# A change to a kernel

A Trainium2 kernel in raw Bass. Each change is traced through the code before it is run; then its result is given, and at the end why.

## The inputs

From the reference program:

~~~python
kernel_name = 'mk_seq_postln_d2_jaxref_r8_17c5dd'
~~~

The reference program's inputs, by name, type and shape:

~~~text
L0_attn_x: float32 [4, 512, 128]
L0_attn_Wq: float32 [128, 128]
L0_attn_bq: float32 [128]
L0_attn_Wk: float32 [128, 32]
L0_attn_bk: float32 [32]
L0_attn_Wv: float32 [128, 32]
L0_attn_bv: float32 [32]
L0_attn_ln_g: float32 [128]
L0_attn_ln_b: float32 [128]
L0_attn_Wo: float32 [128, 128]
L0_attn_bo: float32 [128]
L0_ffn_gate_w: float32 [8, 128]
L0_ffn_w1: float32 [8, 128, 704]
L0_ffn_w2: float32 [8, 704, 128]
L0_ffn_w3: float32 [8, 128, 704]
L1_attn_Wq: float32 [128, 64]
L1_attn_Wk: float32 [128, 64]
L1_attn_Wv: float32 [128, 128]
L1_ffn_W1: float32 [128, 512]
L1_ffn_b1: float32 [512]
L1_ffn_quantum_phases: float32 [512]
L1_ffn_quantum_weights_real: float32 [512]
L1_ffn_quantum_weights_imag: float32 [512]
L1_ffn_W2: float32 [512, 128]
L1_ffn_b2: float32 [128]
~~~

## The kernel

This version passes the check below. Parts that the changes do not touch are left out, as marked.

~~~python
from contextlib import ExitStack
import numpy as np
import concourse.bass as bass
from concourse import mybir
FP32 = mybir.dt.float32
FP32R = mybir.dt.float32r
BF16 = mybir.dt.bfloat16
I32 = mybir.dt.int32
ALU = mybir.AluOpType
ACT = mybir.ActivationFunctionType
AX = mybir.AxisListType
P = 128
B, S, D = 4, 512, 128
NT = S // P
H, G, HD = 4, 4, 8
NH = H * G
KV = H * HD
PARTS = 3
TERMS = PARTS * PARTS
ROWS = 96
E, FF0 = 4, 704
FULL = FF0 // P
TAIL = FF0 - FULL * P
NM = E * FF0 // P
DQ = 64
FF1 = 512
NF = FF1 // P
EPS = 1e-5
NEG = -1e30
SCALE0 = float(HD) ** -0.5
SCALE1 = float(DQ) ** -0.5
TWO_PI = 2.0 * np.pi
PI_C1 = 6.28125
PI_C2 = float(np.float32(TWO_PI - PI_C1))
TURN = float(np.nextafter(np.float32(TWO_PI), np.float32(0)))
ROUND = 1.5 * 2.0 ** 23
RSQRT_SEED = float(0x5F3759DF)
MAX_GROUPS = [(qt, h0, hn) for qt, hn in ((0, 4), (1, 2), (2, 1), (3, 1)) for h0 in range(0, NH, 2 * hn)]
UNITS = [[(0, h, 0, 0), (3, h, 512, 384), (1, h, 640, 128)] for h in range(H)]
UNITS.append([(2, h, 256 * h, 256) for h in range(H)])
NU = len(UNITS)
PLACE = {(kb, h): (u, col, q0) for u, unit in enumerate(UNITS) for kb, h, col, q0 in unit}
DOWN_BANKS = (5, 6, 7, 4)
W3_BANKS = [(1, 3)[m % 2] if m < 4 else (3, 6, 1)[m % 3] for m in range(NM)]
W3_BEFORE = [max([k for k in range(m) if W3_BANKS[k] == W3_BANKS[m]], default=None) for m in range(NM)]
GROUPS1 = [(0, 2), (2, 1), (3, 1)]
NB1 = len(GROUPS1)
EXPERT_TILES = [[FULL * e + j for j in range(FULL)] + [E * FULL + e // 2] for e in range(E)]
W_TURNS = 10
N_FRONT = 39
N_BACK = 57
X1, S1, T1, V1, A1 = (6, 8, 10), (11, 12, 17), (14, 15, 19), (15, 16, 19), (12, 13, 18)
FILL = (8, 3, 4, 6)
DOWN_PIECES = NT * E * 2
DOWN_EARLY = 21
LN_STAGES = 14
X3_EARLY = 5
OUT_AT = 14
N_VEC = 4 * NF + E + 4
def tiles_of(dst, src):
    pairs = [(dst[:, 0:E * FULL, :].rearrange("p (e n) c -> p e (n c)", e=E), src[:, :, 0:FULL * P])]
    for m in range(E // 2):
        pairs.append((dst[:, E * FULL + m, :].rearrange("p (e c) -> p e c", e=2),
                      src[:, 2 * m:2 * m + 2, FULL * P:FF0]))
    return pairs
class Chain:
    def __init__(self, eng, sem, per):
        self.eng, self.sem, self.per = eng, sem, per
    def begin(self, b):
        self.base, self.n = b * self.per, 0
    def mark(self, ins):
        self.n += 1
        ins.then_inc(self.sem, 1)
    def wait(self):
        self.eng.wait_ge(self.sem, self.base + self.n)
    def link(self, ins):
        self.mark(ins)
        self.wait()
    def end(self):
        assert self.n == self.per, (self.n, self.per)
def build(nc, x, Wq0, bq0, Wk0, bk0, Wv0, bv0, ln_g, ln_b, Wo0, bo0, gate_w, w1, w2, w3,
          Wq1, Wk1, Wv1, fW1, fb1, theta, w_real, w_imag, fW2, fb2, out):
    ctx = ExitStack()
    with ctx:
        def sb(name, shape, dt=FP32):
            return ctx.enter_context(nc.sbuf_tensor(name, shape, dt))
        def sem(name):
            return ctx.enter_context(nc.semaphore(name))
# ... lines 89 to 91 left out
        before = sb("before", [P, E, E])
# ... lines 93 to 104 left out
        up_hi = [sb(f"up{n}_hi", [P, NM, P], FP32R) for n in range(2)]
        up_lo = [sb(f"up{n}_lo", [P, NM, P], FP32R) for n in range(2)]
# ... lines 107 to 132 left out
        rden0 = sb("rden0", [P, NT, NH])
        att = sb("att", [P, NT, D])
        attn = sb("attn", [P, NT, D])
# ... lines 136 to 145 left out
        silu = sb("silu", [P, 3, S])
# ... lines 147 to 168 left out
        stats = [sb(f"stats{n}", [P, NT, 6]) for n in range(2)]
        mv = [sb(f"mv{n}", [P, NT, 2]) for n in range(2)]
        ln_s = [sb(f"ln_s{n}", [P, 4, NT]) for n in range(2)]
        ps = ctx.enter_context(nc.psum_tensor("ps", [P, 8, 512], FP32))
        q_scr = nc.dram_tensor("q_scr", (PARTS, HD, NH, S), BF16, kind="Internal").ap()
        k_scr = nc.dram_tensor("k_scr", (PARTS, HD, H, S), BF16, kind="Internal").ap()
# ... lines 175 to 203 left out
        act_gate = sem("act_gate")
        act_silu = sem("act_silu")
        pool_mask = sem("pool_mask")
        dve_part = sem("dve_part")
        act_part = sem("act_part")
        dve_qk = sem("dve_qk")
        dve_max = sem("dve_max")
        dve_mrow = sem("dve_mrow")
        dve_uT = sem("dve_uT")
        dve_o = sem("dve_o")
        dve_z = sem("dve_z")
        dve_wo = sem("dve_wo")
        dve_x1 = sem("dve_x1")
        dve_x1lo = sem("dve_x1lo")
        dve_lg = sem("dve_lg")
        dve_cw = sem("dve_cw")
        dve_hid = sem("dve_hid")
        ch0 = sem("ch0")
        pe_down = sem("pe_down")
        pe_x2 = sem("pe_x2")
        pe_s1 = sem("pe_s1")
        pe_pT = sem("pe_pT")
        pe_av1 = sem("pe_av1")
        pe_x3 = sem("pe_x3")
        pe_h1 = sem("pe_h1")
        pe_y = sem("pe_y")
        act_qk1 = sem("act_qk1")
        act_p1 = sem("act_p1")
        act_x3 = sem("act_x3")
        act_h1 = sem("act_h1")
        act_sin = sem("act_sin")
        act_relu = sem("act_relu")
        pool_x3 = sem("pool_x3")
        dve_y2 = sem("dve_y2")
        dve_x2 = sem("dve_x2")
        dve_x2T = sem("dve_x2T")
        dve_v1 = sem("dve_v1")
# ... lines 241 to 251 left out
        NG = len(MAX_GROUPS)
        NQ = G * NU
# ... lines 254 to 256 left out
        def row(ap, n):
            return ap.rearrange("(a n) -> a n", a=1).to_broadcast([P, n])
        N_FIRST, N_SMALL = 13, 10
        Z_DOWN, Z_CONST = 2, 8
        def first(b):
            return isinstance(b, int) and b == 0
        @block.sync
        def _(sp):
            def load(dst, src, done=w_in):
                sp.dma_start(dst, src).then_inc(done, 16)
            def load_x(b):
                if not first(b):
                    sp.wait_ge(x_res, 1 * b)
                sp.dma_start(xin[:], x_v[bass.ds(b, 1)].rearrange("a p t d -> p (a t) d")).then_inc(x_in, 16)
            def restack(b):
                for n, (scr, parts) in enumerate(((q_scr, qparts), (k_scr, kparts))):
                    sp.wait_ge(dve_qk, 2 * b + 1 + n)
                    for a in range(PARTS):
                        sp.dma_start(scr[a].rearrange("d h n -> h d n"), parts[:, a, :]).then_inc(qk_out, 16)
                sp.wait_ge(qk_out, 16 * 2 * PARTS * (b + 1))
                for a in range(PARTS):
                    rows = slice(PARTS * HD * a, PARTS * HD * (a + 1))
                    sp.dma_start(qstack[rows], q_scr[a].rearrange("d h n -> d (h n)").unsqueeze(0)
                                 .to_broadcast([PARTS, HD, NH * S])).then_inc(qk_in, 16)
                sp.dma_start(kstack[0:TERMS * HD], k_scr.rearrange("c d h n -> (c d) (h n)").unsqueeze(0)
                             .to_broadcast([PARTS, PARTS * HD, H * S])).then_inc(qk_in, 16)
            def restack_max(b):
                sp.wait_ge(dve_mrow, 2 * b + 2)
                for a in range(PARTS):
                    sp.dma_start(qstack[ROWS + a:ROWS + a + 1], mparts[:, a, :]).then_inc(m_in, 16)
            def store(b):
                sp.wait_ge(dve_y, 1 * b + 1)
                sp.dma_start(out_v[bass.ds(b, 1)].rearrange("a p t d -> p (a t) d"), y[:]).then_inc(y_out, 16)
# ... lines 290 to 301 left out
            for w, src in enumerate((w1, w3)):
                sp.dma_start(stage[:, w], src[0:E].rearrange("e d n -> d e n")).then_inc(w_up_in, 16)
            load(bo_r[:], row(bo0, D))
            load(wo0[:], Wo0)
# ... lines 306 to 315 left out
            for e in range(E):
# ... lines 317 to 320 left out
                sp.dma_start(down[p0:p0 + TAIL, n0 + FULL, :], w2[e, FULL * P:, :]).then_inc(w_down_in, 16)
            def element(b, more):
                if more:
                    load_x(b + 1)
                restack_max(b)
                if more:
                    restack(b + 1)
# ... lines 328 to 336 left out
        def _(pool):
# ... lines 338 to 351 left out
            gp.affine_select(out=before[:], in_=before[:], compare_op=ALU.is_gt, fill=0.0, base=0,
                             pattern=[[1, E], [-1, E]], channel_multiplier=0).then_inc(w_pool, 1)
            gp.memset(vext[:, :, :, HD:HD + 1], 1.0).then_inc(w_pool, 1)
            pool.wait_ge(w_pool, 4)
            gp.tensor_copy(ident_h[:], ident[:]).then_inc(w_pool, 1)
            gp.memset(warm[:, 2:3], 0.0).then_inc(y_out, 1)
            def residual_x(b):
                if first(b):
                    pool.wait_ge(pe_proj, 1)
                else:
                    pool.wait_ge(dve_wo, 1 * b)
                gp.tensor_tensor(xres[:], xin[:], bo_r[:].unsqueeze(1).to_broadcast([P, NT, D]),
                                 ALU.add).then_inc(x_res, 1)
# ... lines 365 to 380 left out
            def residual_x3(b):
                pool.wait_ge(pe_x3, 1 * b + 1)
                gp.tensor_tensor(x3[:], x3[:], b2_r[:].unsqueeze(1).to_broadcast([P, NT, D]),
                                 ALU.add).then_inc(pool_x3, 1)
# ... lines 385 to 403 left out
        def _(act):
            sc = nc.scalar
            def xT_out(b):
                act.wait_ge(pe_proj, 4 * b + 1)
                if not (isinstance(b, int) and b < 3):
                    act.wait_ge(y_out, 16 * (b - 2) + 1)
                sc.activation(xT, ps[:, 0, :], ACT.Copy).then_inc(act_xT, 1)
            def load_table(func, n):
                sc.activation(warm[:, n:n + 1], ident[:, 0:1], func)
            def part(b, which, a):
                dst, src, bias = ((qparts, ps[:, 1, :], bq_c), (kparts, ps[0:KV, 2, :], bk_c[0:KV]))[which]
                if a == 0:
                    act.wait_ge(pe_proj, 4 * b + 2 + which)
                    if which == 0 and not first(b):
                        act.wait_ge(qk_out, 16 * 2 * PARTS * b)
                    sc.activation(dst[:, a, :], src, ACT.Identity, bias=bias).then_inc(act_part, 1)
                else:
                    act.wait_ge(dve_part, 3 * b + 1 + which)
                    sc.activation(dst[:, a, :], rest[which], ACT.Copy).then_inc(act_part, 1)
            def exps(b, n):
                g, u = n // NU, n % NU
                act.wait_ge(pe_unit, NQ * b + n + 1)
                if n == 0 and first(b):
                    act.wait_ge(w_lo, 7)
                if g < 2:
                    if u == 0 and not first(b):
                        act.wait_ge(pe_down, NT * b)
                else:
                    act.wait_ge(pe_av, G * b + g - 1)
                pair = 2 * (n % 2)
                sc.activation(probs[:, g % 2, u, :].rearrange("p (a n) -> p a n", a=2),
                              ps[:, pair:pair + 2, :], ACT.Exp, scale=SCALE0).then_inc(act_exp, 1)
            def zT_out(b):
                act.wait_ge(pe_tail, 4 * b + 1)
                sc.activation(zT[:], ps[:, 7, :], ACT.Identity, bias=lnb_c,
                              scale=lng_c).then_inc(act_zT, 1)
            def x1_hi_out(b):
                act.wait_ge(pe_tail, 4 * b + 3)
                if not first(b):
                    act.wait_ge(pe_up, 2 * NM * b)
                sc.activation(x1_hi[:], ps[:, 7, :], ACT.Copy).then_inc(act_x1T, 1)
            def x1T_out(b):
                act.wait_ge(dve_x1lo, 1 * b + 1)
                sc.activation(x1T[:], ps[:, 7, :], ACT.Copy).then_inc(act_x1T, 1)
            def gate_tanh(b):
                act.wait_ge(dve_lg, 2 * b + 2)
                sc.activation(lgx[:, 3], lgx[:, 2], ACT.Tanh).then_inc(act_gate, 1)
            def silus(b, m):
                act.wait_ge(pe_up, 2 * NM * b + 2 * m + 1)
                if not (first(b) and m < 3):
                    act.wait_ge(dve_hid, NM * b + m - 2)
                sc.activation(silu[:, m % 3, :], ps[:, 2 * (m % 2), :], ACT.Silu).then_inc(act_silu, 1)
            def qk1_out(b):
                act.wait_ge(pe_x2, 4 * b + 2)
                sc.activation(q1[:], ps[:, 6, :], ACT.Copy).then_inc(act_qk1, 1)
                act.wait_ge(pe_x2, 4 * b + 3)
                sc.activation(k1a[:], ps[:, 5, :], ACT.Copy).then_inc(act_qk1, 1)
            def exp1(b, n):
                t0, nt = GROUPS1[n]
                act.wait_ge(dve_m1, NB1 * b + n + 1)
                if n == 2:
                    act.wait_ge(pe_pT, NB1 * b + 1)
                col = 0
                for t in range(t0, t0 + nt):
                    w = (t + 1) * P
                    last = sc.activation(prob1[n][:, col:col + w], ps[:, 5 + n % 2, col:col + w], ACT.Exp,
                                         bias=nmax1[:, 1, t:t + 1], scale=SCALE1,
                                         accum_out=den1[:, 0, t:t + 1])
                    col += w
                last.then_inc(act_p1, 1)
            def x3_out(b):
                act.wait_ge(pe_x3, 1 * b + 1)
                sc.activation(x3_hi[:], ps[:, 6, :], ACT.Copy).then_inc(act_x3, 1)
            def hidden1_out(b, f):
                act.wait_ge(pe_h1, NF * b + f + 1)
                sc.activation(actT[:, f, :], ps[:, 5 + f % 2, :], ACT.Identity, bias=fb1_c[:, f:f + 1])
                sc.activation(ang[:, f, :], ps[:, 5 + f % 2, :], ACT.Identity, bias=th[:, 0, f:f + 1],
                              scale=0.1 / TWO_PI).then_inc(act_h1, 1)
            def sines(b, f):
                act.wait_ge(dve_ang, NF * b + f + 1)
                sc.activation(ang[:, f, :], ang[:, f, :], ACT.Sin, scale=TURN).then_inc(act_sin, 1)
            def rectify(b, f):
                act.wait_ge(dve_act, NF * b + f + 1)
                sc.activation(actT[:, f, :], actT[:, f, :], ACT.Relu).then_inc(act_relu, 1)
            xT_out(0)
            act.wait_ge(w_dve, 1)
# ... lines 490 to 492 left out
            act.wait_ge(w_dve, W_TURNS)
            sc.activation(th[:, 4:6, :], th[:, 2:4, :], ACT.Sin, scale=TURN).then_inc(w_act, 1)
            act.wait_ge(w_up_in, 32)
            for n, hi in enumerate(up_hi):
                for dst, src in tiles_of(hi, stage[:, n]):
                    sc.activation(dst, src, ACT.Copy).then_inc(w_hi, 1)
            act.wait_ge(w_in, 16 * N_SMALL)
            sc.activation(f1_hi[:], f1[:], ACT.Copy).then_inc(w_hi, 1)
            load_table(ACT.Exp, 1)
            def element(b, more, back):
                prev = b - 1
                for n in range(NQ):
# ... lines 505 to 562 left out
        def _(pe):
            mm, tr = nc.tensor.matmul, nc.tensor.transpose
            def split3(dst, hi, lo, vhi, vlo):
                mm(dst, hi, vhi, start=True, stop=False)
                mm(dst, hi, vlo, start=False, stop=False)
                return mm(dst, lo, vhi, start=False, stop=True)
            def cols(t):
                return slice(t * P, (t + 1) * P)
            def project(b):
                pe.wait_ge(x_in, 16 * b + 16)
                for t in range(NT):
                    last = tr(ps[:, 0, cols(t)], xin[:, t, :], ident[:])
                last.then_inc(pe_proj, 1)
            def project_qk(b):
                pe.wait_ge(act_xT, 1 * b + 1)
                mm(ps[:, 1, :], wq0[:], xT, start=True, stop=True).then_inc(pe_proj, 1)
                mm(ps[0:KV, 2, :], wk0[:], xT, start=True, stop=True).then_inc(pe_proj, 1)
            def project_v(b):
                for t in range(NT):
                    last = mm(ps[:, 3, KV * t:KV * (t + 1)], xT[:, cols(t)], wv0[:], start=True, stop=True)
                last.then_inc(pe_proj, 1)
            def keep_clock(n, bank):
                for _ in range(n):
                    mm(ps[:, bank, 0:P], ident[:], ident[:], start=True, stop=True)
            def scores_for_max(b, j):
# ... lines 588 to 593 left out
                elif not first(b):
                    pe.wait_ge(dve_hid, NM * b - 1 + j)
                for k in range(2 * hn):
                    dst = ps[:, pair + k // hn, k % hn * n:(k % hn + 1) * n]
# ... lines 598 to 601 left out
            def transpose_max(b):
                pe.wait_ge(dve_max, NG * (b + 1))
                for t in range(NT):
                    last = tr(ps[0:NH, 0, cols(t)], negmax[:, t, :], ident[:])
                last.then_inc(pe_mrow, 1)
            def exact_unit(b, n):
                g, u = n // NU, n % NU
                pair = 2 * (n % 2)
                if n == 0:
                    pe.wait_ge(m_in, 16 * PARTS * (b + 1))
                if n >= 2:
                    pe.wait_ge(act_exp, NQ * b + n - 1)
                for kb, h, col, q0 in UNITS[u]:
                    n_q = S - q0
                    last = mm(ps[:, pair + col // 512, col % 512:col % 512 + n_q], kstack[:, h, cols(kb)],
                              qstack[:, H * g + h, q0:S], start=True, stop=True)
                last.then_inc(pe_unit, 1)
            def values(b, g, k):
                bank = (7, 4)[g % 2]
                if k == 0:
                    pe.wait_ge(pool_mask, NQ * b + NU * g + H)
                    if g == 0:
                        pe.wait_ge(dve_part, 3 * b + 3)
                    elif g >= 2:
                        pe.wait_ge(dve_uT, G * b + g - 1)
                elif k == 2:
                    pe.wait_ge(pool_mask, NQ * b + NU * (g + 1))
                for kb in ((0,), (1, 3), (2,))[k]:
                    for h in range(H):
                        u, col, q0 = PLACE[kb, h]
                        last = mm(ps[32 * h:32 * h + 32, bank, q0:S], vext[:, kb, h, :],
                                  probs[:, g % 2, u, col:col + S - q0], start=(kb == 0), stop=(kb == 2))
                if k == 2:
                    last.then_inc(pe_av, 1)
            def transpose_o(b, t):
                if t == 0:
                    pe.wait_ge(dve_uT, G * (b + 1))
                if t >= 2:
                    pe.wait_ge(dve_o, NT * b + t - 1)
                for g in range(G):
                    last = tr(ps[:, (7, 4)[t % 2], cols(g)], uT[:, g, cols(t)], ident[:])
                last.then_inc(pe_o, 1)
            def transpose_z(b):
                pe.wait_ge(dve_z, 1 * b + 1)
                for t in range(NT):
                    last = tr(ps[:, 7, cols(t)], attn[:, t, :], ident[:])
                last.then_inc(pe_tail, 1)
            def project_out(b):
                pe.wait_ge(act_zT, 1 * b + 1)
                for t in range(NT):
                    last = mm(ps[:, 4, cols(t)], zT[:, cols(t)], wo0[:], start=True, stop=True)
                last.then_inc(pe_tail, 1)
            def transpose_x1(b):
                pe.wait_ge(dve_x1, 1 * b + 1)
                for t in range(NT):
                    last = tr(ps[:, 7, cols(t)], x1[:, t, :], ident[:])
                last.then_inc(pe_tail, 1)
            def gate(b):
                pe.wait_ge(act_x1T, 2 * b + 2)
                for t in range(NT):
                    last = mm(ps[:, 4, E * t:E * (t + 1)], x1T[:, cols(t)], gateT, start=True, stop=True)
                last.then_inc(pe_tail, 1)
            def experts_up(b, m, more):
                if m == 0:
                    pe.wait_ge(dve_x1lo, 1 * b + 1)
                if m >= 2:
                    pe.wait_ge(act_silu, NM * b + m - 1)
                elif m == 1 and more:
                    pe.wait_ge(dve_part, 3 * b + 5)
                split3(ps[:, 2 * (m % 2), :], up_hi[0][:, m, :], up_lo[0][:, m, :],
                       x1_hi[:], x1_lo[:]).then_inc(pe_up, 1)
                if W3_BEFORE[m] is not None:
                    pe.wait_ge(dve_hid, NM * b + W3_BEFORE[m] + 1)
                elif m < 2 and more:
                    pe.wait_ge(dve_part, 3 * b + (4, 6)[m])
                split3(ps[:, W3_BANKS[m], :], up_hi[1][:, m, :], up_lo[1][:, m, :],
                       x1_hi[:], x1_lo[:]).then_inc(pe_up, 1)
            def experts_down(b, n):
                t, e, half = n // (2 * E), n // 2 % E, n % 2
                if n == 0:
                    pe.wait_ge(dve_hid, NM * (b + 1))
                for j in ((0, 1, 2), (3, 4, 5))[half]:
                    last = mm(ps[:, DOWN_BANKS[t], cols(e)], hidT[:, EXPERT_TILES[e][j], cols(t)],
                              down[:, e * (FULL + 1) + j, :], start=(e == 0 and j == 0),
                              stop=(j == FULL), skip_group_check=True)
                if e == E - 1 and half:
                    last.then_inc(pe_down, 1)
            def project1(b, k):
                if k == 0:
                    pe.wait_ge(dve_x2, 1 * b + 1)
                    for t in range(NT):
                        last = tr(ps[:, 5, cols(t)], x2[:, t, :], ident[:])
                    last.then_inc(pe_x2, 1)
                elif k == 1:
                    pe.wait_ge(dve_x2T, 1 * b + 1)
                    mm(ps[:, 6, :], wq1[:].rearrange("p a d -> p (a d)"), x2T[:], start=True, stop=True).then_inc(pe_x2, 1)
                    mm(ps[:, 5, :], wk1[:].rearrange("p a d -> p (a d)"), x2T[:], start=True, stop=True).then_inc(pe_x2, 1)
                else:
                    pe.wait_ge(dve_q1, 1 * b + 1)
                    for t in range(NT):
                        last = mm(ps[:, 6, cols(t)], x2T[:, cols(t)], wv1[:], start=True, stop=True)
                    last.then_inc(pe_x2, 1)
            def scores1(b, n):
                t0, nt = GROUPS1[n]
                if n == 0:
                    pe.wait_ge(dve_k1, 1 * b + 1)
                elif n == 1:
                    pe.wait_ge(dve_v1, 1 * b + 1)
                else:
                    pe.wait_ge(dve_r3, NB1 * b + 1)
                col = 0
                for t in range(t0, t0 + nt):
                    w = (t + 1) * P
                    dst = ps[:, 5 + n % 2, col:col + w]
                    mm(dst, q1[:, cols(t)], k1a[:, 0:w], start=True, stop=False)
                    mm(dst, q1[:, cols(t)], k1b[:, 0:w], start=False, stop=False)
                    last = mm(dst[:, t * P:w], ident_h[:], future_h[:, 0, :], start=False, stop=True)
                    col += w
                last.then_inc(pe_s1, 1)
            def transpose_p1(b, n):
                t0, nt = GROUPS1[n]
                pe.wait_ge(act_p1, NB1 * b + n + 1)
                for k in range(sum(t + 1 for t in range(t0, t0 + nt))):
                    last = tr(ps[:, 5 + n % 2, cols(k)], prob1[n][:, cols(k)], ident[:])
                last.then_inc(pe_pT, 1)
            def values1(b, n):
                t0, nt = GROUPS1[n]
                pe.wait_ge(dve_pT, NB1 * b + n + 1)
                k = 0
                for t in range(t0, t0 + nt):
                    for kb in range(t + 1):
                        last = mm(ps[:, 5 + n % 2, cols(t - t0)], probT1[n][:, cols(k)], v1[:, kb, :],
                                  start=(kb == 0), stop=(kb == t))
                        k += 1
                last.then_inc(pe_av1, 1)
            def transpose_x3(b):
                pe.wait_ge(dve_x3, 1 * b + 1)
                for t in range(NT):
                    last = tr(ps[:, 6, cols(t)], x3[:, t, :], ident[:])
                last.then_inc(pe_x3, 1)
            def hidden1(b, f):
                if f == 0:
                    pe.wait_ge(dve_x3lo, 1 * b + 1)
                if f >= 2:
                    pe.wait_ge(act_h1, NF * b + f - 1)
                split3(ps[:, 5 + f % 2, :], f1_hi[:, cols(f)], f1_lo[:, cols(f)],
                       x3_hi[:], x3_lo[:]).then_inc(pe_h1, 1)
            def output1(b, f):
                if f == 0:
                    pe.wait_ge(act_h1, NF * b + 3)
                pe.wait_ge(act_relu, NF * b + f + 1)
                for t in range(NT):
                    last = mm(ps[:, 5, cols(t)], actT[:, f, cols(t)], f2[:, f, :], start=(f == 0 and t == 0),
                              stop=(f == NF - 1), skip_group_check=True)
                if f == NF - 1:
                    last.then_inc(pe_y, 1)
            pe.wait_ge(w_pool, Z_CONST)
            pe.wait_ge(w_first, 16 * N_FIRST)
            tr(ps[:, 5, 0:N_VEC], vec_rows[:], ident[0:N_VEC, 0:N_VEC]).then_inc(w_pe, 1)
            project(0)
            project_qk(0)
            project_v(0)
            pe.wait_ge(w_in, 16 * N_SMALL)
            def element(b, more, back):
                prev = b - 1
                for j in range(NG):
                    scores_for_max(b, j)
                    if back and j < DOWN_EARLY:
                        experts_down(prev, j)
                    elif not back:
                        keep_clock(2, 7)
                transpose_max(b)
                if back:
                    for n in range(DOWN_EARLY, DOWN_PIECES):
                        experts_down(prev, n)
                for n in range(NQ):
                    exact_unit(b, n)
                    for step, at in ((project1, X1), (scores1, S1), (transpose_p1, T1), (values1, V1)):
                        for k in range(len(at)):
                            if back and at[k] == n:
                                step(prev, k)
                    if n > NU and 1 <= n % NU <= 3:
                        values(b, n // NU - 1, n % NU - 1)
                for k in range(3):
                    values(b, G - 1, k)
                for t in range(NT):
                    transpose_o(b, t)
                if more:
                    project(b + 1)
                    project_qk(b + 1)
                keep_clock(FILL[0], 0)
                transpose_z(b)
                keep_clock(FILL[1], 0)
                project_out(b)
                if back:
                    transpose_x3(prev)
                if more:
                    project_v(b + 1)
                if back:
                    hidden1(prev, 0)
                    hidden1(prev, 1)
                keep_clock(FILL[2], 0)
                transpose_x1(b)
                keep_clock(FILL[3], 0)
                if first(b):
                    pe.wait_ge(w_lo, 7)
                for m in range(NM):
                    experts_up(b, m, more)
                    if m == 1:
                        gate(b)
                        if back:
                            hidden1(prev, 2)
                            hidden1(prev, 3)
                    if back and 9 <= m < 13:
                        output1(prev, m - 9)
                if first(b):
                    pe.wait_ge(w_down_in, 16 * 2 * E)
            element(0, True, False)
            with pe.Fori(1, B - 1) as b:
                element(b, True, True)
            element(B - 1, False, True)
            for n in range(DOWN_PIECES):
                experts_down(B - 1, n)
            for k in range(3):
                project1(B - 1, k)
            for k in (0, 2):
                for step in (scores1, transpose_p1, values1):
                    for n in range(k, min(k + 2, NB1)):
                        step(B - 1, n)
            transpose_x3(B - 1)
            for f in range(NF):
                hidden1(B - 1, f)
            for f in range(NF):
                output1(B - 1, f)
        @block.vector
        def _(dve):
            ve = nc.vector
            front = Chain(dve, ch0, N_FRONT)
            back = Chain(dve, ch1, N_BACK)
            def per_tile(ap):
                return ap.unsqueeze(2).to_broadcast([P, NT, D])
            def layer_norm(chain, n, src, dst, done, stages=range(LN_STAGES)):
                s = ln_s[n]
                for k in stages:
                    if k > 0:
                        chain.wait()
                    if k == 0:
                        for t in range(NT):
                            last = ve.bn_stats(stats[n][:, t, :], src[:, t, :])
                        chain.mark(last)
                    elif k == 1:
                        ve.memset(s[:, 2, 0:1], 0.0)
                        for t in range(NT):
                            last = ve.bn_aggr(mv[n][:, t, :], stats[n][:, t, :])
                        chain.mark(last)
                    elif k == 2:
                        chain.mark(ve.tensor_scalar(s[:, 0, :], mv[n][:, :, 1], EPS, None, ALU.add))
                    elif k == 3:
                        chain.mark(ve.tensor_scalar(s[:, 1, :].bitcast(I32), s[:, 0, :].bitcast(I32),
                                                    -0.5, RSQRT_SEED, ALU.mult, ALU.add))
                    elif k < LN_STAGES - 1:
                        if k % 3 == 1:
                            ins = ve.tensor_tensor(s[:, 2, :], s[:, 1, :], s[:, 1, :], ALU.mult)
                        elif k % 3 == 2:
                            ins = ve.scalar_tensor_tensor(s[:, 3, :], s[:, 2, :], -0.5, s[:, 0, :],
                                                          ALU.mult, ALU.mult)
                        else:
                            ins = ve.scalar_tensor_tensor(s[:, 1, :], s[:, 3, :], 1.5, s[:, 1, :],
                                                          ALU.add, ALU.mult)
                        chain.mark(ins)
                    else:
                        for t in range(NT):
                            last = ve.tensor_scalar(dst[:, t, :], src[:, t, :], mv[n][:, t, 0:1],
                                                    s[:, 1, t:t + 1], ALU.subtract, ALU.mult)
                        last.then_inc(done, 1)
            def part_rest(b, which, a):
                dst, src, bias = ((qparts, ps[:, 1, :], bq_c), (kparts, ps[0:KV, 2, :], bk_c[0:KV]))[which]
                work = rest[which]
                dve.wait_ge(act_part, 4 * b + 2 * a - 1 + which)
                if a == 1:
                    ve.scalar_tensor_tensor(work, src, bias, dst[:, 0, :], ALU.add,
                                            ALU.subtract).then_inc(dve_part, 1)
                else:
                    ve.tensor_tensor(dst[:, 2, :], work, dst[:, 1, :], ALU.subtract).then_inc(dve_qk, 1)
            def values_in(b):
                dve.wait_ge(pe_proj, 4 * b + 4)
                if not first(b):
                    dve.wait_ge(pe_av, G * b)
                ve.tensor_tensor(vext[:, :, :, 0:HD],
                                 ps[:, 3, 0:NT * KV].rearrange("p (t h d) -> p t h d", t=NT, h=H),
                                 bv_r[:].rearrange("p (a h d) -> p a h d", a=1, h=H).to_broadcast([P, NT, H, HD]),
                                 ALU.add).then_inc(dve_part, 1)
            def maxima(b, j):
                qt, h0, hn = MAX_GROUPS[j]
                n = (qt + 1) * P
                dve.wait_ge(pe_max, NG * b + j + 1)
                if j == 0 and not first(b):
                    dve.wait_ge(pe_mrow, 1 * b)
                pair = 2 * (j % 2)
                ve.tensor_reduce(negmax[:, qt, h0:h0 + 2 * hn].rearrange("p (a h) -> p a h", a=2),
                                 ps[:, pair:pair + 2, 0:hn * n].rearrange("p a (h n) -> p a h n", h=hn),
                                 axis=AX.X, op=ALU.max, negate=True).then_inc(dve_max, 1)
            def max_parts(b):
                dve.wait_ge(pe_mrow, 1 * b + 1)
                if not first(b):
                    dve.wait_ge(m_in, 16 * PARTS * b)
                front.link(ve.tensor_copy(mparts[:, 0, :], ps[0:NH, 0, :]))
                ve.tensor_tensor(mrow[:], ps[0:NH, 0, :], mparts[:, 0, :], ALU.subtract).then_inc(dve_mrow, 1)
                dve.wait_ge(dve_mrow, 2 * b + 1)
                front.link(ve.tensor_copy(mparts[:, 1, :], mrow[:]))
                ve.tensor_tensor(mparts[:, 2, :], mrow[:], mparts[:, 1, :], ALU.subtract).then_inc(dve_mrow, 1)
            def uT_out(b, g):
                dve.wait_ge(pe_av, G * b + g + 1)
                ve.tensor_copy(uT[:, g, :], ps[:, (7, 4)[g % 2], :]).then_inc(dve_uT, 1)
            def divide(b, t):
                dve.wait_ge(pe_o, NT * b + t + 1)
                if t == 0 and not first(b):
                    dve.wait_ge(dve_z, 1 * b)
                heads = ps[:, (7, 4)[t % 2], :].rearrange("p (h c) -> p h c", c=32)
                front.link(ve.reciprocal(rden0[:, t, :], heads[:, :, HD]))
                ve.tensor_tensor(att[:, t, :].rearrange("p (h c) -> p h c", c=HD), heads[:, :, 0:HD],
                                 rden0[:, t, :].unsqueeze(2).to_broadcast([P, NH, HD]),
                                 ALU.mult).then_inc(dve_o, 1)
            def norm_z(b, k):
                if k == 0:
                    dve.wait_ge(dve_o, NT * (b + 1))
                    if not first(b):
                        dve.wait_ge(pe_tail, 4 * b)
                layer_norm(front, 0, att, attn, dve_z, (k,))
            def norm_x1(b, k):
                if k == 0:
                    dve.wait_ge(pe_tail, 4 * b + 2)
                    dve.wait_ge(x_res, 1 * b + 1)
                    ve.tensor_tensor(res1[:].rearrange("p t d -> p (t d)"), ps[:, 4, :],
                                     xres[:].rearrange("p t d -> p (t d)"), ALU.add).then_inc(dve_wo, 1)
                    dve.wait_ge(dve_wo, 1 * b + 1)
                    if not first(b):
                        dve.wait_ge(dve_y2, 2 * b)
                layer_norm(front, 0, res1, x1, dve_x1, (k,))
            def x1_lower(b):
                dve.wait_ge(act_x1T, 2 * b + 1)
                ve.tensor_tensor(x1_lo[:], ps[:, 7, :], x1_hi[:].bitcast(FP32), ALU.subtract).then_inc(dve_x1lo, 1)
            def gate_choice(b, k):
                other = lg[:].unsqueeze(2).to_broadcast([P, NT, E, E])
                own = lg[:].unsqueeze(3).to_broadcast([P, NT, E, E])
                if k == 0:
                    dve.wait_ge(pe_tail, 4 * b + 4)
                    ve.tensor_copy(lg[:].rearrange("p t e -> p (t e)"), ps[:, 4, 0:NT * E]).then_inc(dve_lg, 1)
                elif k == 1:
                    dve.wait_ge(dve_lg, 2 * b + 1)
                    ve.tensor_tensor(cmp4[:, 0], other, own, ALU.is_gt)
                    front.mark(ve.tensor_tensor(cmp4[:, 1], other, own, ALU.is_equal))
                else:
                    front.wait()
                if k == 2:
                    front.mark(ve.tensor_tensor(cmp4[:, 1].rearrange("p t e j -> p t (e j)"),
                                                cmp4[:, 1].rearrange("p t e j -> p t (e j)"),
                                                before[:].rearrange("p e j -> p (e j)").unsqueeze(1)
                                                .to_broadcast([P, NT, E * E]), ALU.mult))
                elif k == 3:
                    front.mark(ve.tensor_tensor(cmp4[:, 0], cmp4[:, 0], cmp4[:, 1], ALU.add))
                elif k == 4:
                    front.mark(ve.tensor_reduce(lgx[:, 0], cmp4[:, 0], axis=AX.X, op=ALU.add))
                elif k == 5:
                    front.mark(ve.tensor_scalar(lgx[:, 0], lgx[:, 0], 2.0, 0.5, ALU.is_lt, ALU.mult))
                elif k == 6:
                    front.mark(ve.tensor_tensor(lgx[:, 1], lgx[:, 0], lg[:], ALU.mult))
                elif k == 7:
                    front.mark(ve.tensor_reduce(lgs[:], lgx[:, 1], axis=AX.X, op=ALU.add))
                elif k == 8:
                    ve.tensor_tensor(lgx[:, 2], lg[:], lgs[:].unsqueeze(2).to_broadcast([P, NT, E]),
                                     ALU.subtract).then_inc(dve_lg, 1)
            def gate_weights(b):
                dve.wait_ge(act_gate, 1 * b + 1)
                ve.scalar_tensor_tensor(cw[:], lgx[:, 3], 1.0, lgx[:, 0], ALU.add, ALU.mult).then_inc(dve_cw, 1)
            def expert_hidden(b, m):
                dve.wait_ge(act_silu, NM * b + m + 1)
                dve.wait_ge(pe_up, 2 * NM * b + 2 * m + 2)
                if m == 0:
                    dve.wait_ge(pe_av, G * (b + 1))
                ve.tensor_tensor(hidT[:, m, :], silu[:, m % 3, :], ps[:, W3_BANKS[m], :],
                                 ALU.mult).then_inc(dve_hid, 1)
            def mix(b, tiles):
                if 0 in tiles:
                    back.begin(b)
                    dve.wait_ge(dve_cw, 1 * b + 1)
                for e in range(E):
                    for t in tiles:
                        if e == 0:
                            dve.wait_ge(pe_down, NT * b + t + 1)
                        src = x1 if e == 0 else res
                        ins = ve.scalar_tensor_tensor(res[:, t, :], ps[:, DOWN_BANKS[t], e * D:(e + 1) * D],
# ... lines 994 to 997 left out
            def norm_x2(b):
                dve.wait_ge(dve_y2, 2 * (b + 1))
                layer_norm(back, 1, res, x2, dve_x2)
            def x2T_out(b):
                dve.wait_ge(pe_x2, 4 * b + 1)
                ve.tensor_copy(x2T[:], ps[:, 5, :]).then_inc(dve_x2T, 1)
            def v1_out(b):
                dve.wait_ge(pe_x2, 4 * b + 4)
                ve.tensor_copy(four[:, 1, :], ps[:, 6, :]).then_inc(dve_v1, 1)
            def qk_halves1(b):
                dve.wait_ge(act_qk1, 2 * b + 1)
                ve.tensor_tensor(q1[64:P, :], ps[64:P, 6, :], q1[64:P, :].bitcast(FP32),
                                 ALU.subtract).then_inc(dve_q1, 1)
                dve.wait_ge(act_qk1, 2 * b + 2)
                ve.tensor_copy(k1b[64:P, :], ps[64:P, 5, :])
                back.link(ve.tensor_tensor(k1b[0:64, :], ps[0:64, 5, :], k1a[0:64, :].bitcast(FP32),
                                           ALU.subtract))
                ve.tensor_tensor(k1a[64:P, :], ps[64:P, 5, :], k1a[64:P, :].bitcast(FP32),
                                 ALU.subtract).then_inc(dve_k1, 1)
            def maximum1(b, n):
                t0, nt = GROUPS1[n]
                dve.wait_ge(pe_s1, NB1 * b + n + 1)
                col = 0
                for t in range(t0, t0 + nt):
                    w = (t + 1) * P
                    last = ve.tensor_reduce(nmax1[:, 0, t:t + 1], ps[:, 5 + n % 2, col:col + w], axis=AX.X,
                                            op=ALU.max, negate=True)
                    col += w
                back.link(last)
                ve.tensor_scalar(nmax1[:, 1, t0:t0 + nt], nmax1[:, 0, t0:t0 + nt], SCALE1, None,
                                 ALU.mult).then_inc(dve_m1, 1)
            def probs_out1(b, n):
                t0, nt = GROUPS1[n]
                dve.wait_ge(pe_pT, NB1 * b + n + 1)
                if n == 2:
                    dve.wait_ge(pe_av1, NB1 * b + 1)
                w = P * sum(t + 1 for t in range(t0, t0 + nt))
                ve.tensor_copy(probT1[n][:, 0:w], ps[:, 5 + n % 2, 0:w]).then_inc(dve_pT, 1)
            def attend1(b, n):
                t0, nt = GROUPS1[n]
                dve.wait_ge(act_p1, NB1 * b + n + 1)
                back.link(ve.reciprocal(den1[:, 1, t0:t0 + nt], den1[:, 0, t0:t0 + nt]))
                dve.wait_ge(pe_av1, NB1 * b + n + 1)
                for t in range(t0, t0 + nt):
                    last = ve.scalar_tensor_tensor(res[:, t, :], ps[:, 5 + n % 2, (t - t0) * D:(t - t0 + 1) * D],
                                                   den1[:, 1, t:t + 1], x2[:, t, :], ALU.mult, ALU.add)
                last.then_inc(dve_r3, 1)
            def norm_x3(b, k):
                if k == 0:
                    dve.wait_ge(dve_r3, NB1 * (b + 1))
                layer_norm(back, 1, res, x3, dve_x3, (k,))
            def x3_lower(b):
                dve.wait_ge(act_x3, 1 * b + 1)
                ve.tensor_tensor(x3_lo[:], ps[:, 6, :], x3_hi[:].bitcast(FP32), ALU.subtract).then_inc(dve_x3lo, 1)
            def angle(b, f, k):
                a = ang[:, f, :]
                if k == 0:
                    dve.wait_ge(act_h1, NF * b + f + 1)
                    if f:
                        dve.wait_ge(dve_ang, NF * b + f)
                    back.mark(ve.tensor_scalar(ang_n[:], a, ROUND, ROUND, ALU.add, ALU.subtract))
                else:
                    back.wait()
                    ve.tensor_tensor(a, a, ang_n[:], ALU.subtract).then_inc(dve_ang, 1)
            def activate(b, f):
                dve.wait_ge(act_sin, NF * b + f + 1)
                ve.scalar_tensor_tensor(actT[:, f, :], ang[:, f, :], th[:, 1, f:f + 1],
                                        actT[:, f, :], ALU.mult, ALU.add).then_inc(dve_act, 1)
            def norm_out(b, k):
                if k == 0:
                    dve.wait_ge(pe_y, 1 * b + 1)
                    dve.wait_ge(pool_x3, 1 * b + 1)
                    back.link(ve.tensor_tensor(res[:].rearrange("p t d -> p (t d)"), ps[:, 5, :],
                                               x3[:].rearrange("p t d -> p (t d)"), ALU.add))
                    dve.wait_ge(y_out, 16 * b + 1)
                layer_norm(back, 1, res, y, dve_y, (k,))
                if k == LN_STAGES - 1:
                    back.end()
            def prepare():
                k = [1]
                def step(ins):
                    k[0] += 1
                    ins.then_inc(w_dve, 1)
                    dve.wait_ge(w_dve, k[0])
# ... lines 1082 to 1110 left out
            prepare()
            def element(b, more, has_back):
                prev = b - 1
                front.begin(b)
# ... lines 1115 to 1210 left out
_INS = ['L0_attn_x', 'L0_attn_Wq', 'L0_attn_bq', 'L0_attn_Wk', 'L0_attn_bk', 'L0_attn_Wv', 'L0_attn_bv',
# ... lines 1212 to 1215 left out
def kernel(**inputs):
# ... lines 1217 to 1220 left out
    for name in _INS:
        a = np.ascontiguousarray(inputs[name])
        arrays[f"in_{name}"] = a
        args.append(nc.dram_tensor(f"in_{name}", a.shape, mybir.dt.from_np(a.dtype), kind="ExternalInput").ap())
    args.append(nc.dram_tensor("out_0", (B, S, D), FP32, kind="ExternalOutput").ap())
# ... lines 1226 to 1229 left out
~~~

## The check

Each version is built for the chip and then run in the instruction-level simulator with its race detector on. The run must end, and the outputs must be finite and agree with the reference within bounds. A version can fail by a data race, a semaphore race, a deadlock, NaN or inf, wrong values, a read of memory that it has not written, or a refusal by the build. The simulator fills memory that was never written with NaN and refuses most reads of bytes that still belong to an earlier tile.

## Change 1, to the kernel above

~~~diff
--- before.py
+++ after.py
@@ -41,7 +41,9 @@
 NU = len(UNITS)
 PLACE = {(kb, h): (u, col, q0) for u, unit in enumerate(UNITS) for kb, h, col, q0 in unit}
 DOWN_BANKS = (5, 6, 7, 4)
+W1_BANKS = [(0, 2, 7, 4)[m % 4] for m in range(NM)]
 W3_BANKS = [(1, 3)[m % 2] if m < 4 else (3, 6, 1)[m % 3] for m in range(NM)]
+W1_BEFORE = [max([k for k in range(m) if W1_BANKS[k] == W1_BANKS[m]], default=None) for m in range(NM)]
 W3_BEFORE = [max([k for k in range(m) if W3_BANKS[k] == W3_BANKS[m]], default=None) for m in range(NM)]
 GROUPS1 = [(0, 2), (2, 1), (3, 1)]
 NB1 = len(GROUPS1)
@@ -49,10 +51,11 @@
 W_TURNS = 10
 N_FRONT = 39
 N_BACK = 57
-X1, S1, T1, V1, A1 = (6, 8, 10), (11, 12, 17), (14, 15, 19), (15, 16, 19), (12, 13, 18)
+X1, S1, T1, V1, A1 = (6, 8, 10), (11, 12, 17), (14, 15, 19), (15, 16), (12, 13, 18)
 FILL = (8, 3, 4, 6)
 DOWN_PIECES = NT * E * 2
 DOWN_EARLY = 21
+DOWN_LATE = 4
 LN_STAGES = 14
 X3_EARLY = 5
 OUT_AT = 14
@@ -219,6 +222,7 @@
         dve_cw = sem("dve_cw")
         dve_hid = sem("dve_hid")
         ch0 = sem("ch0")
+        pe_half = sem("pe_half")
         pe_down = sem("pe_down")
         pe_x2 = sem("pe_x2")
         pe_s1 = sem("pe_s1")
@@ -427,7 +431,10 @@
                     act.wait_ge(w_lo, 7)
                 if g < 2:
                     if u == 0 and not first(b):
-                        act.wait_ge(pe_down, NT * b)
+                        if g == 0:
+                            act.wait_ge(pe_half, 1 * b)
+                        else:
+                            act.wait_ge(pe_down, NT * b)
                 else:
                     act.wait_ge(pe_av, G * b + g - 1)
                 pair = 2 * (n % 2)
@@ -452,7 +459,7 @@
                 act.wait_ge(pe_up, 2 * NM * b + 2 * m + 1)
                 if not (first(b) and m < 3):
                     act.wait_ge(dve_hid, NM * b + m - 2)
-                sc.activation(silu[:, m % 3, :], ps[:, 2 * (m % 2), :], ACT.Silu).then_inc(act_silu, 1)
+                sc.activation(silu[:, m % 3, :], ps[:, W1_BANKS[m], :], ACT.Silu).then_inc(act_silu, 1)
             def qk1_out(b):
                 act.wait_ge(pe_x2, 4 * b + 2)
                 sc.activation(q1[:], ps[:, 6, :], ACT.Copy).then_inc(act_qk1, 1)
@@ -664,11 +671,13 @@
             def experts_up(b, m, more):
                 if m == 0:
                     pe.wait_ge(dve_x1lo, 1 * b + 1)
-                if m >= 2:
-                    pe.wait_ge(act_silu, NM * b + m - 1)
+                if W1_BEFORE[m] is not None:
+                    pe.wait_ge(act_silu, NM * b + W1_BEFORE[m] + 1)
                 elif m == 1 and more:
                     pe.wait_ge(dve_part, 3 * b + 5)
-                split3(ps[:, 2 * (m % 2), :], up_hi[0][:, m, :], up_lo[0][:, m, :],
+                elif m == 3:
+                    pe.wait_ge(dve_lg, 2 * b + 1)
+                split3(ps[:, W1_BANKS[m], :], up_hi[0][:, m, :], up_lo[0][:, m, :],
                        x1_hi[:], x1_lo[:]).then_inc(pe_up, 1)
                 if W3_BEFORE[m] is not None:
                     pe.wait_ge(dve_hid, NM * b + W3_BEFORE[m] + 1)
@@ -686,6 +695,8 @@
                               stop=(j == FULL), skip_group_check=True)
                 if e == E - 1 and half:
                     last.then_inc(pe_down, 1)
+                elif n == DOWN_PIECES - E - 1:
+                    last.then_inc(pe_half, 1)
             def project1(b, k):
                 if k == 0:
                     pe.wait_ge(dve_x2, 1 * b + 1)
@@ -772,18 +783,23 @@
                         keep_clock(2, 7)
                 transpose_max(b)
                 if back:
-                    for n in range(DOWN_EARLY, DOWN_PIECES):
+                    for n in range(DOWN_EARLY, DOWN_PIECES - DOWN_LATE):
                         experts_down(prev, n)
                 for n in range(NQ):
                     exact_unit(b, n)
+                    if back and n < DOWN_LATE:
+                        experts_down(prev, DOWN_PIECES - DOWN_LATE + n)
                     for step, at in ((project1, X1), (scores1, S1), (transpose_p1, T1), (values1, V1)):
                         for k in range(len(at)):
                             if back and at[k] == n:
                                 step(prev, k)
                     if n > NU and 1 <= n % NU <= 3:
                         values(b, n // NU - 1, n % NU - 1)
-                for k in range(3):
-                    values(b, G - 1, k)
+                values(b, G - 1, 0)
+                if back:
+                    values1(prev, NB1 - 1)
+                values(b, G - 1, 1)
+                values(b, G - 1, 2)
                 for t in range(NT):
                     transpose_o(b, t)
                 if more:
@@ -840,13 +856,13 @@
             back = Chain(dve, ch1, N_BACK)
             def per_tile(ap):
                 return ap.unsqueeze(2).to_broadcast([P, NT, D])
-            def layer_norm(chain, n, src, dst, done, stages=range(LN_STAGES)):
+            def layer_norm(chain, n, src, dst, done, stages=range(LN_STAGES), tiles=range(NT)):
                 s = ln_s[n]
                 for k in stages:
                     if k > 0:
                         chain.wait()
                     if k == 0:
-                        for t in range(NT):
+                        for t in tiles:
                             last = ve.bn_stats(stats[n][:, t, :], src[:, t, :])
                         chain.mark(last)
                     elif k == 1:
@@ -918,7 +934,11 @@
                 if t == 0 and not first(b):
                     dve.wait_ge(dve_z, 1 * b)
                 heads = ps[:, (7, 4)[t % 2], :].rearrange("p (h c) -> p h c", c=32)
-                front.link(ve.reciprocal(rden0[:, t, :], heads[:, :, HD]))
+                front.mark(ve.reciprocal(rden0[:, t, :], heads[:, :, HD]))
+                if t:
+                    dve.wait_ge(dve_o, NT * b + t)
+                    ve.bn_stats(stats[0][:, t - 1, :], att[:, t - 1, :])
+                front.wait()
                 ve.tensor_tensor(att[:, t, :].rearrange("p (h c) -> p h c", c=HD), heads[:, :, 0:HD],
                                  rden0[:, t, :].unsqueeze(2).to_broadcast([P, NH, HD]),
                                  ALU.mult).then_inc(dve_o, 1)
@@ -927,7 +947,7 @@
                     dve.wait_ge(dve_o, NT * (b + 1))
                     if not first(b):
                         dve.wait_ge(pe_tail, 4 * b)
-                layer_norm(front, 0, att, attn, dve_z, (k,))
+                layer_norm(front, 0, att, attn, dve_z, (k,), (NT - 1,))
             def norm_x1(b, k):
                 if k == 0:
                     dve.wait_ge(pe_tail, 4 * b + 2)
~~~

### Trace

1. The diff, hunk by hunk.
 - W1_BANKS (0, 2, 7, 4) and W1_BEFORE are added. V1 loses its third entry. DOWN_LATE = 4 is added, with semaphore `pe_half`.
 - `exps`: for g 0 the wait moves from `pe_down` to `pe_half`.
 - `silus`: reads `ps[:, W1_BANKS[m], :]`.
 - `experts_up`: the wait on `act_silu` uses W1_BEFORE, m 3 waits on `dve_lg`, and the output bank moves.
 - `experts_down`: piece 27 increments `pe_half`.
 - PE `element`: four down pieces move behind exact units 0 to 3, and `values1(prev, 2)` moves between `values(b, 3, 0)` and `values(b, 3, 1)`.
 - `layer_norm` takes `tiles`, `divide` runs `bn_stats` for tile t-1, and `norm_z` keeps only tile 3.

2. Constants. NM is 4*704/128 = 22. W1 banks run 0, 2, 7, 4, 0, ..., with m 18 in 7, m 19 in 4, m 20 in 0 and m 21 in 2. W1_BEFORE is None for m 0 to 3, then m-4. W3 banks run 1, 3, 1, 3, 6, 1, 3, ..., with m 20 in 1 and m 21 in 3. W3_BEFORE[4] is None, because m 4 is the first W3 user of bank 6.

3. Does m 2 overwrite bank 7 while x1 is still read there? Its readers are `x1_hi_out`, `x1_lower` and `x1T_out`. m 0 waits `dve_x1lo` at b+1. After m 1, `gate(b)` waits `act_x1T` at 2b+2, which is `x1T_out`. PE issues m 2 behind that wait, so bank 7 is free.

4. Does m 3 overwrite the gate logits in bank 4? `pe.wait_ge(dve_lg, 2 * b + 1)` waits for `ve.tensor_copy(lg[:]..., ps[:, 4, 0:NT * E])`, the reader. This closes. m 1 keeps `dve_part` 3b+5 for bank 2.

5. Reuse in the middle: m 6 writes bank 7 after `act_silu` NM*b+3, which is silu of m 2, its reader. At the end, `scores_for_max` j 0 waits `dve_hid` NM*b-1, covering m 20 in banks 0 and 1. j 1 waits NM*b, covering m 21 in banks 2 and 3. The first down piece waits for all 22 hidden tiles, so bank 7 and bank 4 are free.

6. The old wait at m >= 2 also covered something else. It was `act_silu` NM*b+m-1, so at m 4 PE waited for silu of m 2. Now m 4 waits only for W1_BEFORE[4]+1 = 1, silu of m 0. What else leaned on it? W3 of m 4 writes bank 6 with W3_BEFORE None and m not below 2, so it has no wait of its own.

7. The last earlier user of bank 6 is `hidden1(prev, 3)`, written by PE after m 1 (5 + 3 % 2 = 6). Its readers are the two activations of `hidden1_out(prev, 3)` on ScalarE. No `hidden1` follows it that would wait on `act_h1`. `output1` waits `act_h1` NF*b+3 for f 2 only, and at m 9.

8. What PE has seen before W3 of m 4 in element b >= 1:
 - m 2: `dve_hid` NM*b+1 (hidden tile 0).
 - m 3: `dve_lg` 2b+1 and `dve_hid` NM*b+2 (hidden tile 1, behind silu 1).
 - m 4: `act_silu` NM*b+1.
 None is an increment of `hidden1_out(prev, 3)`. The Trainium skill's PSUM page says ScalarE's queue is strict FIFO, so silu 2 would cover it if issued later, while silu 1 covers it only if ScalarE issues `hidden1_out(prev, 3)` before silu 1. ScalarE's `element` is left out. PE issues m 1's W1 and W3 ahead of `hidden1(prev, 2)` and `(prev, 3)`, so the matching ScalarE order has silu 0 and silu 1 first. In that order PE writes bank 6 while ScalarE may read it. The Trainium skill's PSUM page calls that a collision of TensorE write and ScalarE read.

9. Late down pieces. Pieces 28 to 31 are t 3, e 2 and 3, reading hidT tiles 10 to 14, 15 to 19 and 21. Piece 27 (t 3, e 1, half 1) increments `pe_half` once per element, so `1 * b` is right. exps of g 0 write probs half 0, 5*1024 = 5120 columns, equal to ten tiles of 512: tiles 0 to 9 if the overlay begins at tile 0 with equal element size (declaration left out). Those tiles serve e 0 and 1, whose last reads precede piece 27's end. g 1 still waits `pe_down`.

10. Could the late pieces deadlock? Unit 0 needs `m_in`, from `max_parts` on VectorE. Only a mix of tile 3 issued ahead of `max_parts` would cycle; that order is left out. exps 0 needs `pe_half`, issued before unit 0. Bank 4 is untouched by units 0 to 3, and `project1(prev, 0)` at n 6 waits `dve_x2`, behind every mix read, before values write banks 7 and 4.

11. Moved `values1(prev, 2)`: it waits `dve_pT` 3b'+3 for the copy of the transposes issued at n 19, and writes bank 5 which that copy read. `values(b, 3, 0)` in front needs `dve_uT` 4b+2 and pool masks, neither needing `pe_av1` in the printed bodies. `transpose_x3` follows later behind `dve_x3`.

12. `divide`: t 1 waits `dve_o` 4b+1, so att tile 0 is written before `bn_stats`. t 3 handles tile 2, and `norm_z` k 0 does tile 3 and marks it. The increment on that last instruction stands for the earlier three on the strict FIFO queue, and `bn_aggr` waits for it. mark plus wait equals the old link, so N_FRONT stays 39.

13. Weighing: banks 7 and 4, the down split, the moved values and the statistics close on printed lines, save for left-out orders. The one wait that was removed without a printed replacement is silu 2 ahead of W3 of m 4 in bank 6. Whether it bites rests on the left-out ScalarE order, yet the PE order makes the harmful one the natural one. The forecast is a race on PSUM bank 6 between `split3` of m 4 and `hidden1_out(prev, 3)`, likely rather than certain.

Verdict before the run: it fails with a data race (chance of passing: 44 in 100).

### Result

The version failed with a data race.

~~~text
PsumBankConflict: PSUM bank conflict (core 0): PE WRITE(ps) and the earlier Activation READ(ps) both use PSUM bank 6, partitions 0-31, and nothing orders them: the earlier instruction is Activation instruction #113 and engine PE is only synchronized with Activation instructions through #111.
Prior Instruction I-891 : ACT Activation out=[dt.float32@four_set+1536:[[2048, 128], [1, 512]]] in=[dt.float32@ps_set+3072:[[4096, 128], [1, 512]], dt.float32@th_set+3:[[32, 128], [1, 1]], 0.015915494309189534, 0] func=ActivationFunctionType.Identity  update:S[act_h1]++1
Current Instruction I-2629 :  PE Matmult out=[dt.float32@ps_set+3072:[[4096, 128], [1, 512]]] in=[dt.float32r@x1_hi_set:[[512, 128], [1, 512]], dt.float32r@up1_hi_set+512:[[2816, 128], [1, 128]]] start_tensor_calc=True stop_tensor_calc=False tile_size=(128, 128) tile_position=(0, 0) 
~~~

## Why change 1 failed

Another version passed the same check. Against the failing version:

~~~diff
--- before.py
+++ after.py
@@ -668,7 +668,7 @@
                 for t in range(NT):
                     last = mm(ps[:, 4, E * t:E * (t + 1)], x1T[:, cols(t)], gateT, start=True, stop=True)
                 last.then_inc(pe_tail, 1)
-            def experts_up(b, m, more):
+            def experts_up(b, m, more, back):
                 if m == 0:
                     pe.wait_ge(dve_x1lo, 1 * b + 1)
                 if W1_BEFORE[m] is not None:
@@ -683,6 +683,8 @@
                     pe.wait_ge(dve_hid, NM * b + W3_BEFORE[m] + 1)
                 elif m < 2 and more:
                     pe.wait_ge(dve_part, 3 * b + (4, 6)[m])
+                elif m >= 2 and back:
+                    pe.wait_ge(act_h1, NF * b)
                 split3(ps[:, W3_BANKS[m], :], up_hi[1][:, m, :], up_lo[1][:, m, :],
                        x1_hi[:], x1_lo[:]).then_inc(pe_up, 1)
             def experts_down(b, n):
@@ -822,7 +824,7 @@
                 if first(b):
                     pe.wait_ge(w_lo, 7)
                 for m in range(NM):
-                    experts_up(b, m, more)
+                    experts_up(b, m, more, back)
                     if m == 1:
                         gate(b)
                         if back:
~~~

The reported pair is `hidden1_out(prev, 3)`'s second activation, which reads `ps[:, 5 + f % 2, :]` (bank 6) and increments `act_h1`, against the first matmul of the W3 `split3` for m = 4. That matmul's weight operand is `up1_hi_set+512`, which is tile 4 of 128 columns. `W3_BANKS[4]` is 6 and `W3_BEFORE[4]` is None, so the W3 half has no wait of its own.

The removed line `pe.wait_ge(act_silu, NM * b + m - 1)` made PE wait at m = 4 for silu 2. The message does not show silu 2, but the version before the change passed with no other printed wait between the two, so ScalarE issues silu 2 after that activation. The new wait asks at m = 4 only for `NM * b + 1`, silu 0. The message shows PE synchronized with Activation through #111, while the reader is #113.

The repair passes `back` into `experts_up` and adds `elif m >= 2 and back: pe.wait_ge(act_h1, NF * b)`. Only m = 4 reaches it, and NF*b is the total after the previous element's four hidden tiles, so it waits for the reader itself. That is a cure.

The rule is in the PSUM page: TensorE writing a bank and quadrant while ScalarE reads it raises `PSUM_COLLISION`, and nothing stalls. A chip is exposed when the two overlap; how often is not run.

The trace in hindsight. The forecast was right, by the real cause. Steps 6 to 8 decided it: the old `act_silu` threshold covered bank 6 by way of silu 2, and W3 of m = 4 had nothing else. Step 8 rested on left-out ScalarE order; the message settles that the reader comes after the last Activation instruction PE had waited for. Steps 9 and 10 left the probs overlay and the order of mix open; the passing version leaves those lines unchanged and passes, which settles them for the check only.

To carry over. When a wait's threshold is lowered because one bank rotation got longer, list every other bank whose reuse leaned on the old threshold, above all a first use with no wait of its own.
